# A change to a kernel

A Trainium2 kernel in raw Bass. Each change is traced through the code before it is run; then its result is given, and at the end why.

## The inputs

The reference program's inputs, by name, type and shape:

~~~text
L0_attn_x: float32 [2, 1024, 128]
L0_attn_Wq: float32 [128, 128]
L0_attn_bq: float32 [128]
L0_attn_Wk: float32 [128, 128]
L0_attn_bk: float32 [128]
L0_attn_Wv: float32 [128, 128]
L0_attn_bv: float32 [128]
L0_ffn_router_w: float32 [8, 128]
L0_ffn_w1: float32 [8, 128, 512]
L0_ffn_b1: float32 [8, 512]
L0_ffn_w2: float32 [8, 512, 128]
L0_ffn_b2: float32 [8, 128]
L0_c: float32 [2, 128]
L0_wmod: float32 [128, 768]
L1_attn_Wq: float32 [128, 1024]
L1_attn_Wk: float32 [128, 1024]
L1_attn_Wv: float32 [128, 1024]
L1_attn_Wo: float32 [1024, 128]
L1_attn_rel_emb: float32 [32, 16]
L1_ffn_wi: float32 [512, 128]
L1_ffn_bi: float32 [512]
L1_ffn_wo: float32 [128, 512]
L1_ffn_bo: float32 [128]
L1_ffn_lora_A: float32 [8, 16, 128]
L1_ffn_lora_B: float32 [8, 512, 16]
L1_ffn_gate_w: float32 [8, 128]
L1_ffn_gate_b: float32 [8]
L1_c: float32 [2, 128]
L1_wmod: float32 [128, 768]
~~~

## The kernel

This version passes the check below. Parts that the changes do not touch are left out, as marked.

~~~python
from contextlib import ExitStack
import numpy as np
import concourse.bass as bass
from concourse import mybir
F32 = mybir.dt.float32
F32R = mybir.dt.float32r
BF16 = mybir.dt.bfloat16
U32 = mybir.dt.uint32
ALU = mybir.AluOpType
ACT = mybir.ActivationFunctionType
AX = mybir.AxisListType
P = 128
B, S, D = 2, 1024, 128
TB = S // P
NT = B * TB
E = 8
F = 512
FC = F // P
N = B * S
CAP = -(-3 * N // (2 * E))
CT = CAP // P
H, DK = 16, 64
PAIRS = H // 2
R = 16
BUCKETS = 32
EPS = 1e-5
QK_SCALE = float(D) ** -0.5
NEG = -3.0e38
VEC = 2048
STRIP = S + (TB - 1) * P
CK = 512
UNITS = PAIRS * B
TILES = UNITS * TB
GROUPS = TILES // 2
FILLS = TILES // 4
RING = 3
ROWS = 64
def rel_one_hot():
    hot = np.zeros((BUCKETS, VEC), np.float32)
    for col in range(VEC - 1):
        rel = col - (S - 1)
        n = abs(rel)
        if n < 8:
# ... lines 44 to 50 stand in the diff
          L1_attn_Wq, L1_attn_Wk, L1_attn_Wv, L1_attn_Wo, L1_attn_rel_emb,
          L1_ffn_wi, L1_ffn_bi, L1_ffn_wo, L1_ffn_bo, L1_ffn_lora_A, L1_ffn_lora_B,
          L1_ffn_gate_w, L1_ffn_gate_b, L1_c, L1_wmod, out):
    with ExitStack() as ctx:
        ctx.enter_context(nc.allow_non_contiguous_dma(reason="small weight rearrangements"))
        def sb(name, shape, dt=F32):
            return ctx.enter_context(nc.sbuf_tensor(name, shape, dt))
        def ps(name, cols):
            return ctx.enter_context(nc.psum_tensor(name, [P, cols], F32))
        slots_in = nc.dram_tensor("slots_in", (E * CAP + N, D), F32, kind="Internal").ap()
        slots_out = nc.dram_tensor("slots_out", (E * CAP, D), F32, kind="Internal").ap()
        bias_vec = nc.dram_tensor("bias_vec", (H, VEC), F32, kind="Internal")
        x = sb("x", [P, NT, D])
        h_high = sb("h_high", [P, N], F32R)
        h_low = sb("h_low", [P, N], F32R)
        h_parts = (h_high, h_low)
        with nc.sbuf_tensor("arena", [P, 8 * N], F32) as arena:
            pass
        soft = sb("soft", [P, RING, 2, S])
        PTs = sb("PTs", [P, 2, 2, TB, 2 * P])
        ctxs = sb("ctxs", [P, 4, 2 * P])
        w_parts = sb("w_parts", [P, 2, 2, CK], F32R)
        hT = sb("hT", [P, N])
        ident = sb("ident", [P, P])
        mod = sb("mod", [P, 2, B, 4, D])
        modc = sb("modc", [P, 2, 4, B])
        bst = sb("bst", [P, NT, 6])
# ... lines 78 to 96 stand in the diff
        iota8 = st[:, 1, 0:E]
        def part(region, at, n):
            return region[:, at:at + n]
# ... lines 100 to 105 left out
        before = part(arena, 15876, 64).bitcast(BF16)
# ... lines 107 to 112 left out
        flat = strips[:, :, :, :].rearrange("p a h n -> p (a h n)")
        q0T, k0T = part(flat, 0, N), part(flat, N, N)
        v0 = part(flat, 2 * N, N).rearrange("p (t d) -> p t d", t=NT)
# ... lines 116 to 123 left out
        lowrank = [part(h_high, 0, 512), part(h_high, 512, 512)]
        masked = h_low[:, :].rearrange("p (j a n) -> p j a n", j=2, a=2)
        passes = ((0, 0), (1, 0), (0, 1))
        hot_wide = part(flat, 0, 8 * P).rearrange("p (j t d) -> p j t d", j=2, t=4)
        h = probs[:, :, :].rearrange("p a (t d) -> p (a t) d", d=D)
        tmp = probsT[:, :, :, :, :].rearrange("p a h k q -> p (a h k) q")
        tmp1, tmp2 = tmp[:, 0:NT, :], tmp[:, NT:2 * NT, :]
        gates = mod[:, :, :, 0:4:3, :].rearrange("p l b m d -> p (l b) m d")
# ... lines 132 to 137 left out
        rows = V1[0:ROWS, 1, 0, :]
        vec_sb = arena[0:H, 8192:8192 + VEC]
        hot_sb = arena[32:32 + BUCKETS, 8192:8192 + VEC]
# ... lines 141 to 151 stand in the diff
            if name not in sems:
                sems[name] = ctx.enter_context(nc.semaphore("s_" + name))
            return sems[name]
        C_B1, C_BQ, C_BK, C_BI, C_C, C_RW, C_GW, NROWS = 0, 32, 33, 34, 38, 42, 50, 58
        WI, LA, WO, LB = 0, 4, 5, 9
        def bc_rows(ap, n):
# ... lines 158 to 163 stand in the diff
        def out_of(f):
            mine = [g for g in range(f + 1) if (fills0[g][0] == "v") == (fills0[f][0] == "v")]
            return ("v0_out" if fills0[f][0] == "v" else "qk0_out"), len(mine)
        def load_strips(sp, p):
            sp.dma_start(strips[:, p % 2, :, :],
# ... lines 169 to 190 stand in the diff
            kind, q = chunks[c]
            act.wait_ge(ev("proj_full"), 6 * u + c + 1)
            if kind == "v":
                if u >= 2:
# ... lines 195 to 204 stand in the diff
                return
            k = 0 if kind == "q" else 2
            dve.wait_ge(ev("high_out"), 6 * u + c + 1)
            dve.scalar_tensor_tensor(out=qk[u % 2][:, k + 1, q * CK:(q + 1) * CK], in0=chunk_bank(u, c),
# ... lines 209 to 243 stand in the diff
            if i == 0:
                pe.wait_ge(ev("low_out"), 4 * u + 4)
# ... lines 246 to 249 left out
            for k in range(2):
                for m, (qp, kp) in enumerate(((0, 2), (0, 3), (1, 2))):
                    for hd in range(2):
                        mine = slice(hd * DK, hd * DK + DK)
                        ins = pe.matmul(SC[hd][:, k * CK:(k + 1) * CK], qk[u % 2][mine, qp, i * P:(i + 1) * P],
                                        qk[u % 2][mine, kp, k * CK:(k + 1) * CK], start=(m == 0), stop=(m == 2))
# ... lines 256 to 301 stand in the diff
        def pe_slot(pe, n):
            if n + 2 < TILES:
                pe_scores(pe, n + 2)
            if 0 <= n < TILES:
                pe_turn(pe, n, 0)
# ... lines 307 to 341 stand in the diff
            elif what == "turn":
# ... lines 343 to 353 stand in the diff
            dve.wait_ge(ev("scores"), m + 1)
# ... lines 355 to 392 stand in the diff
            sp.dma_start(rows[C_B1:C_B1 + 32, :], L0_ffn_b1.rearrange("e (c f) -> (e c) f", c=FC)).then_inc(ev("ld_rows"), 16)
            sp.dma_start(rows[C_BQ:C_BQ + 1, :], L0_attn_bq.unsqueeze(0)).then_inc(ev("ld_rows"), 16)
# ... lines 395 to 400 left out
            for b in range(B):
# ... lines 402 to 405 left out
            sp.dma_start(bvb, L0_attn_bv.unsqueeze(0).to_broadcast([P, D])).then_inc(ev("ld_bv"), 16)
# ... lines 407 to 411 left out
            sp.dma_start(b2b, L0_ffn_b2.unsqueeze(0).to_broadcast([P, E, D])).then_inc(ev("ld_b2"), 16)
# ... lines 413 to 424 left out
            for half in range(2):
                at = half * E * CT // 2
                sp.dma_start(slot_rows[:, at:at + E * CT // 2, :],
                             slots_in[at * P:(at + E * CT // 2) * P, :].rearrange("(t p) d -> p t d", p=P)).then_inc(ev("slots_loaded%d" % half), 16)
            for e in range(E):
                sp.wait_ge(ev("expert_out"), e + 1)
# ... lines 431 to 437 stand in the diff
                    load_strips(sp, p + 1)
            sp.dma_start(raw[:, WI:WI + FC, :], L1_ffn_wi.rearrange("(c p) d -> p c d", p=P)).then_inc(ev("ld_ffn"), 16)
# ... lines 440 to 444 left out
            sp.dma_start(bob, L1_ffn_bo.unsqueeze(0).to_broadcast([P, D])).then_inc(ev("ld_ffn"), 16)
# ... lines 446 to 454 left out
        def _(pool):
            steps = [0]
            def link(ins):
                steps[0] += 1
                ins.then_inc(ev("pool_step"), 1)
                pool.wait_ge(ev("pool_step"), steps[0])
# ... lines 461 to 480 left out
            for b in range(B):
                pool.tensor_tensor(wog[:, b, :, :], woall[:, :, :], bc_tiles(mod[:, 1, b, 0, :], PAIRS), ALU.mult).then_inc(ev("wog_ready"), 1)
            for b in range(B):
                pool.wait_ge(ev("h_ready"), 4 + 2 * b + 2)
                link(pool.tensor_tensor(tmp2[:, tiles(b), :], h[:, tiles(b), :], bc_tiles(mod[:, 0, b, 2, :], TB), ALU.mult))
                link(pool.tensor_tensor(tmp2[:, tiles(b), :], tmp2[:, tiles(b), :], bc_tiles(mod[:, 0, b, 1, :], TB), ALU.add))
            pool.wait_ge(ev("slots_zeroed"), 16)
            pool.wait_ge(ev("slot_numbers"), 1)
# ... lines 489 to 520 stand in the diff
                link(pool.tensor_copy(w_parts[:, w, 0, :], full))
                pool.tensor_tensor(w_parts[:, w, 1, :], full, w_parts[:, w, 0, :].bitcast(F32),
                                   ALU.subtract).then_inc(ev("ffn_w_split"), 1)
            for k in range(4):
                pool.wait_ge(ev("hT_ready"), 12 + k + 1)
                at = slice(k * 512, (k + 1) * 512)
                link(pool.tensor_copy(h_ffn[0][:, at], hT[:, at]))
                pool.tensor_tensor(h_ffn[1][:, at], hT[:, at], h_ffn[0][:, at].bitcast(F32),
                                   ALU.subtract).then_inc(ev("ffn_h_split"), 1)
        @block.scalar
        def _(act):
            act.wait_ge(ev("rows_turned"), 1)
            act.copy(cols[:, 0:NROWS], MI[:, 0:NROWS]).then_inc(ev("cols_ready"), 1)
            act.wait_ge(ev("cols_ready"), 1)
            act.activation(siluT, cols[:, C_C:C_C + 4], ACT.Exp, scale=-1.0).then_inc(ev("silu_exp"), 1)
            act.wait_ge(ev("w0_turned"), 1)
            act.copy(w0T.rearrange("p w d -> p (w d)"), SC[0][:, 0:384]).then_inc(ev("w0T_ready"), 1)
            def norm_roots(n, batches=(0, 1)):
                for b in batches:
                    act.wait_ge(ev("var_ready"), 2 * n + b + 1)
                    act.activation(st[:, 3, tiles(b)], st[:, 2, tiles(b)], ACT.Sqrt).then_inc(ev("root_ready"), 1)
            def norm_out(n, batches=(0, 1)):
                layer, m = n // 2, 2 * (n % 2)
                if n == 0:
# ... lines 545 to 556 stand in the diff
                act.copy(mod[:, k // 2, k % 2, :, :].rearrange("p m d -> p (m d)"), four_sc[k]).then_inc(ev("mod_copied"), 1)
            norm_out(0)
            for k in range(4):
                act.wait_ge(ev("vec_full"), k + 1)
                act.mul(vec_sb[:, k * 512:(k + 1) * 512], four[k][0:H, :], -1.0).then_inc(ev("vec_ready"), 1)
            act.wait_ge(ev("gates_ready"), 1)
            n_qk = 0
            for f, (kind, b, half) in enumerate(fills0):
                if kind == "v":
                    continue
                act.wait_ge(ev("proj0_full"), f + 1)
                dst, col = (q0T, C_BQ) if kind == "q" else (k0T, C_BK)
                act.activation(dst[:, b * S + half * 512:b * S + half * 512 + 512], four[f % 4], ACT.Identity,
                               bias=cols[:, col:col + 1]).then_inc(ev("qk0_out"), 1)
                n_qk += 1
            for i in range(NT + 2):
                if i < NT:
                    w = (i % TB + 1) * P
                    act.wait_ge(ev("nmax0"), i + 1)
# ... lines 576 to 582 stand in the diff
                    act.wait_ge(ev("pt0A_full"), j + 1)
                    if j >= 4:
                        act.wait_ge(ev("pv0"), j - 3)
                    act.copy(tmp[:, (j % 4) * TB:(j % 4) * TB + m, :].rearrange("p k q -> p (k q)"),
                             PT[0][:, 0:m * P]).then_inc(ev("pt0A_out"), 1)
            for b in range(B):
                norm_roots(1, (b,))
# ... lines 590 to 592 left out
            for k in range(0, 6, 2):
                act.wait_ge(ev("slots_turned"), k + 1)
                act.copy(slotT[:, k * 512:(k + 1) * 512], four[k % 4]).then_inc(ev("slotT_act"), 1)
            for e in range(E):
                for c in range(FC):
# ... lines 598 to 600 left out
                    act.activation(gelu[:, e % 2, c, 0:CAP], four_sc[c][:, 0:CAP], ACT.Gelu,
                                   bias=cols[:, e * FC + c:e * FC + c + 1]).then_inc(ev("gelu_out"), 1)
            norm_roots(2, (0,))
            norm_out(2, (0,))
            for c in range(6):
                act_chunk(act, 0, c)
# ... lines 607 to 613 stand in the diff
            norm_roots(3, (1,))
            norm_out(3, (1,))
            act.wait_ge(ev("logits_shifted"), 2)
            act.activation(rt[:, 1, :, :], rt[:, 0, :, :], ACT.Exp).then_inc(ev("router_exp"), 1)
            for k in range(4):
# ... lines 619 to 621 left out
                act.copy(lowrank[0], MI[:, :]).then_inc(ev("low_ready"), 1)
                for j in range(2):
                    for c in range(FC):
# ... lines 625 to 628 left out
                        act.activation(act_r[:, j, c, :], four_sc[n % 4], ACT.Relu,
                                       bias=cols[:, C_BI + c:C_BI + c + 1]).then_inc(ev("relu_out"), 1)
        @block.vector
        def _(dve):
            steps = [0]
            def link(ins):
                steps[0] += 1
                ins.then_inc(ev("dve_step"), 1)
                dve.wait_ge(ev("dve_step"), steps[0])
            tt, ts, red = dve.tensor_tensor, dve.tensor_scalar, dve.tensor_reduce
            dve.wait_ge(ev("silu_exp"), 1)
            link(ts(siluT, siluT, 1.0, None, ALU.add))
            link(dve.reciprocal(siluT, siluT))
            tt(siluT, siluT, cols[:, C_C:C_C + 4], ALU.mult).then_inc(ev("silu_ready"), 1)
            def norm_variance(n, b):
# ... lines 644 to 646 left out
                ts(st[:, 2, tiles(b)], mv[:, tiles(b), 1], EPS, None, ALU.add).then_inc(ev("var_ready"), 1)
            def norm_stats(n, batches=(0, 1)):
                for b in batches:
# ... lines 650 to 656 stand in the diff
                    norm_variance(n, b)
            def norm_rows(n, batches=(0, 1)):
                for b in batches:
# ... lines 660 to 662 left out
                    link(dve.reciprocal(st[:, 4, tiles(b)], root))
                    link(tt(st[:, 4, tiles(b)], st[:, 4, tiles(b)], var, ALU.mult))
                    link(tt(st[:, 4, tiles(b)], st[:, 4, tiles(b)], root, ALU.add))
                    link(ts(st[:, 4, tiles(b)], st[:, 4, tiles(b)], 0.5, None, ALU.mult))
                    link(dve.reciprocal(st[:, 5, tiles(b)], st[:, 4, tiles(b)]))
                    for t in range(b * TB, b * TB + TB):
                        ins = ts(h[:, t, :], x[:, t, :], mv[:, t, 0:1], st[:, 5, t:t + 1], ALU.subtract, ALU.mult)
# ... lines 670 to 674 left out
            view = MI[:, 64:64 + 16].rearrange("p (l m b) -> p l m b", l=2, m=4)
            dve.tensor_copy(modc[:, :, 0:4:2, :], view[:, :, 0:4:2, :]).then_inc(ev("modc_ready"), 1)
            ts(modc[:, :, 1:4:2, :], view[:, :, 1:4:2, :], 1.0, None, ALU.add).then_inc(ev("modc_ready"), 1)
# ... lines 678 to 684 left out
            ts(mod[:, 0, :, 2, :], mod[:, 0, :, 2, :], 1.0, None, ALU.add).then_inc(ev("gates_ready"), 1)
            dve.wait_ge(ev("gates_ready"), 1)
            dve.wait_ge(ev("ld_bv"), 16)
            for f, (kind, b, half) in enumerate(fills0):
# ... lines 689 to 691 left out
                t0 = b * TB + 4 * half
                tt(v0[:, t0:t0 + 4, :], four[f % 4].rearrange("p (t d) -> p t d", d=D), bc_tiles(bvb, 4),
                   ALU.add).then_inc(ev("v0_out"), 1)
            dve.wait_ge(ev("consts"), 8)
            for i in range(NT + 4):
                if i < NT:
                    w = (i % TB + 1) * P
                    dve.wait_ge(ev("scores0"), i + 1)
                    link(tt(SC[i % 2][:, w - P:w], SC[i % 2][:, w - P:w], causal, ALU.add))
                    link(red(st[:, 6, i:i + 1], SC[i % 2][:, 0:w], AX.X, ALU.max))
                    ts(nmax[:, i % 4:i % 4 + 1], st[:, 6, i:i + 1], -QK_SCALE, None, ALU.mult).then_inc(ev("nmax0"), 1)
                if 2 <= i < NT + 2:
# ... lines 704 to 706 left out
                    if m > 0:
                        if j >= 4:
                            dve.wait_ge(ev("pv0"), j - 3)
                        dve.tensor_copy(tmp[:, (j % 4) * TB + 4:(j % 4) * TB + 4 + m, :].rearrange("p k q -> p (k q)"),
                                        PT[1][:, 0:m * P]).then_inc(ev("pt0B_out"), 1)
# ... lines 712 to 720 stand in the diff
                    dve.wait_ge(ev("att0_out"), j + 1)
                if i == TB + 4:
# ... lines 723 to 726 left out
            def router_probs(n):
                lg = MI[:, 0:NT * E].rearrange("p (t e) -> p t e", e=E)
                dve.wait_ge(ev("logits_full"), n + 1)
                if n == 1:
                    dve.wait_ge(ev("ld_ffn"), 16 * 9)
                    link(tt(rt[:, 0, :, :], lg, bc_tiles(gbb, NT), ALU.add))
# ... lines 733 to 735 left out
                tt(rt[:, 0, :, :], rt[:, 0, :, :], bc_rows(st[:, 7, :], E), ALU.subtract).then_inc(ev("logits_shifted"), 1)
                dve.wait_ge(ev("router_exp"), n + 1)
                link(red(st[:, 6, :], rt[:, 1, :, :], AX.X, ALU.add))
                link(dve.reciprocal(st[:, 6, :], st[:, 6, :]))
# ... lines 740 to 761 left out
            tt(slot_g, st[:, 4, :], st[:, 5, :], ALU.add).then_inc(ev("slot_numbers"), 1)
            for k in range(1, 6, 2):
                dve.wait_ge(ev("slots_turned"), k + 1)
                dve.tensor_copy(slotT[:, k * 512:(k + 1) * 512], four[k % 4]).then_inc(ev("slotT_dve"), 1)
            dve.wait_ge(ev("ld_b2"), 16)
            for e in range(E):
                dve.wait_ge(ev("expert_full"), e + 1)
                tt(slot_rows[:, e * CT:(e + 1) * CT, :], PT[e % 2][:, 0:CAP].rearrange("p (t d) -> p t d", d=D),
                   bc_tiles(b2b[:, e, :], CT), ALU.add).then_inc(ev("expert_out"), 1)
            for b in range(B):
                for q in (2 * b, 2 * b + 1):
                    quarter = slice(4 * q, 4 * q + 4)
                    dve.wait_ge(ev("gathered%d" % q), 16 * 4)
                    for t in range(4 * q, 4 * q + 4):
                        ins = dve.scalar_tensor_tensor(out=tmp1[:, t, :], in0=tmp1[:, t, :], scalar=st[:, 7, t:t + 1],
                                                       in1=mod[:, 0, b, 3, :], op0=ALU.mult, op1=ALU.mult)
                    link(ins)
                    ins = tt(x[:, quarter, :], x[:, quarter, :], tmp1[:, quarter, :], ALU.add)
# ... lines 780 to 787 left out
            for c in range(3):
                dve_chunk(dve, 0, c)
# ... lines 790 to 796 stand in the diff
                    norm_rows(3, (0,))
            norm_stats(3, (1,))
# ... lines 799 to 801 left out
            link(dve.scalar_tensor_tensor(out=rt[:, 0, :, :], in0=rt[:, 2, :, :], scalar=-2.0, in1=rt[:, 0, :, :],
                                          op0=ALU.mult, op1=ALU.add))
            first_max(st[:, 5, :], rt[:, 3, :, :])
            link(tt(rt[:, 3, :, :], rt[:, 3, :, :], rt[:, 2, :, :], ALU.subtract))
            ts(st[:, 4, :], st[:, 5, :], 1.0, None, ALU.mult).then_inc(ev("hot2_ready"), 1)
            dve.wait_ge(ev("hot2_ready"), 1)
            link(tt(st[:, 7, :], st[:, 7, :], st[:, 5, :], ALU.add))
            def write_out(k):
                dve.wait_ge(ev("y_full"), k + 1)
                y = h[:, 4 * k:4 * k + 4, :]
                dve.scalar_tensor_tensor(out=y, in0=bc_tiles(bob, 4), scalar=2.0,
                                         in1=CX[:, :].rearrange("p (t d) -> p t d", d=D), op0=ALU.mult, op1=ALU.add).then_inc(ev("y_out"), 1)
# ... lines 814 to 818 left out
                tt(x[:, 4 * k:4 * k + 4, :], x[:, 4 * k:4 * k + 4, :], y, ALU.add).then_inc(ev("y_ready"), 1)
# ... lines 820 to 824 left out
            for k in range(4):
                dve.wait_ge(ev("low_ready"), k + 1)
                tt(lowrank[1], MI[:, :], lowrank[0].bitcast(F32), ALU.subtract).then_inc(ev("low_split"), 1)
                dve.wait_ge(ev("low_split"), k + 1)
                for j in range(2):
# ... lines 830 to 833 left out
                    tt(masked[:, j, 1, :], PT[j][:, :], lowrank[1].bitcast(F32), ALU.mult).then_inc(ev("masked"), 1)
# ... lines 835 to 838 left out
                for c in range(FC):
                    dve.wait_ge(ev("relu_out"), 8 * k + FC + c + 1)
                    tt(act_r[:, 0, c, :], act_r[:, 0, c, :], act_r[:, 1, c, :], ALU.add).then_inc(ev("hidden_sum"), 1)
            write_out(3)
        @block.tensor
        def _(pe):
# ... lines 845 to 850 left out
            pe.transpose(MI[:, 0:NROWS], rows[0:NROWS, :], ident[0:NROWS, 0:NROWS]).then_inc(ev("rows_turned"), 1)
# ... lines 852 to 864 left out
            for layer in range(2):
                for n, m in enumerate((0, 1, 3, 4)):
                    at = 64 + layer * 8 + n * 2
# ... lines 868 to 883 left out
            for k in range(4):
                mm(four[k][0:H, :], rel_sb, hot_sb[:, k * 512:(k + 1) * 512], start=True, stop=True).then_inc(ev("vec_full"), 1)
            pe.wait_ge(ev("vec_ready"), 4)
            for f, (kind, b, half) in enumerate(fills0):
# ... lines 888 to 890 left out
                pe.wait_ge(ev("hT_ready"), 2 * b + half + 1)
                at = b * S + half * 512
# ... lines 893 to 901 left out
            for i in range(NT + 3):
                if i < NT:
                    b, w = i // TB, (i % TB + 1) * P
                    if i >= 2:
                        pe.wait_ge(ev("exp0"), i - 1)
# ... lines 907 to 911 left out
                if 2 <= i < NT + 2:
                    j = i - 2
                    pe.wait_ge(ev("exp0"), j + 1)
# ... lines 915 to 958 left out
            ins = mm(MI[:, P:2 * P], before, hot1b[:, 1:, :].rearrange("p t e -> p (t e)"), start=False, stop=True,
                     skip_group_check=True)
# ... lines 961 to 977 left out
            for e in range(E + 1):
# ... lines 979 to 984 left out
                if e >= 1:
# ... lines 986 to 989 left out
                    for t in range(CT):
                        for c in range(FC):
                            ins = mm(PT[d % 2][:, t * P:(t + 1) * P], gelu[:, d % 2, c, t * P:(t + 1) * P], w2[:, d, c, :],
# ... lines 993 to 996 left out
            keep_clock(four_sc[3], 24)
            norm(2, (0,))
            pe.wait_ge(ev("h_split"), 2)
# ... lines 1000 to 1002 left out
            pe.wait_ge(ev("h_split"), 4)
            pe.wait_ge(ev("wog_ready"), 2)
            for n in range(-2, TILES + 3):
# ... lines 1006 to 1012 stand in the diff
                for c in range(FC):
                    if k >= 1:
                        pe.wait_ge(ev("relu_out"), 8 * k - 3 + c)
                    for n, (wp, hp) in enumerate(passes):
                        mm(four_sc[c], w_parts[:, 0, wp, c * P:(c + 1) * P], h_ffn[hp][:, k * 512:(k + 1) * 512],
                           start=(n == 0), stop=False, skip_group_check=True)
# ... lines 1019 to 1021 left out
            def choices(k):
                if k >= 1:
                    pe.wait_ge(ev("low_split"), k)
                mm(MI[:, :], wT[:, LA, :], hT[:, k * 512:(k + 1) * 512], start=True, stop=True).then_inc(ev("low_full"), 1)
                for j in range(2):
                    if k == 0 and j == 0:
                        keep_clock(CX, 10)
# ... lines 1029 to 1077 left out
~~~

## The check

Each version is built for the chip and then run in the instruction-level simulator with its race detector on. The run must end, and the outputs must be finite and agree with the reference within bounds. A version can fail by a data race, a semaphore race, a deadlock, NaN or inf, wrong values, a read of memory that it has not written, or a refusal by the build. The simulator fills memory that was never written with NaN and refuses most reads of bytes that still belong to an earlier tile. The race detector takes semaphore waits and drains, with what follows from them, as order. Queue order serves between TensorE's matmuls and transposes, except in the row-tile case below; on another engine it does not order a compute instruction's write after an earlier compute instruction's read, whatever the distance. It also counts as data races, when nothing orders them, two engines on one PSUM bank and 32-partition quadrant, reads included; two matmuls from different row tiles of one tiling mode into one bank and quadrant; and two Pool instructions in which different Q7 cores both read or both write the same 16 partitions, the cores being counted from each operand's start partition. A wait on an engine's compute instruction covers its earlier compute instructions. Most reads of SBUF or PSUM bytes last written under another tensor's name are refused, padding included.

## Change 1, to the kernel above

~~~diff
--- before.py
+++ after.py
@@ -44,7 +44,7 @@
             bucket = n
         else:
             bucket = min(8 + (n * n // 64).bit_length() - 1, 15)
-        hot[bucket + (16 if rel > 0 else 0), col] = 1.0
+        hot[bucket + (16 if rel > 0 else 0), VEC - 2 - col] = 1.0
     return hot
 def build(nc, rel_hot, L0_attn_x, L0_attn_Wq, L0_attn_bq, L0_attn_Wk, L0_attn_bk, L0_attn_Wv, L0_attn_bv,
           L0_ffn_router_w, L0_ffn_w1, L0_ffn_b1, L0_ffn_w2, L0_ffn_b2, L0_c, L0_wmod,
@@ -78,19 +78,21 @@
         mv = sb("mv", [P, NT, 2])
         cols = sb("cols", [P, ROWS])
         probs = sb("probs", [P, 2, S])
+        raw_qk = sb("raw_qk", [P, 2, CK])
+        wo_out = sb("wo_out", [P, 2, 2, 2, D])
         qk0 = sb("qk0", [P, 4, S], F32R)
         with nc.sbuf_tensor("probsT", [P, 2, 2, TB, P], F32) as probsT:
             pass
         qk1 = sb("qk1", [P, 4, S], F32R)
         qk = (qk0, qk1)
         V1 = sb("V1", [P, 2, TB, P])
-        wpair = sb("wpair", [P, 3, P])
-        wsplit = sb("wsplit", [P, 2, 2, P], F32R)
+        wpair = sb("wpair", [P, 2, 3, P])
+        wsplit = sb("wsplit", [P, 2, 2, 2, P], F32R)
         strips = sb("strips", [P, 2, 2, STRIP])
         Rsb = sb("Rsb", [P, 1, P])
         nmax = sb("nmax", [P, 2 * RING])
-        rsum = sb("rsum", [P, 8])
-        rinv = sb("rinv", [P, 2 * RING])
+        rsum = sb("rsum", [P, 2, 8])
+        rinv = sb("rinv", [P, 2, 8])
         woall = sb("woall", [P, PAIRS, D])
         wog = sb("wog", [P, B, PAIRS, D])
         st = sb("st", [P, 8, NT])
@@ -141,11 +143,12 @@
         rel_sb = arena[32:32 + BUCKETS, 8192 + VEC:8192 + VEC + H]
         zero_rows = part(arena, 11264, E * CAP)
         SC = [ps("SC0", 2 * 512), ps("SC1", 2 * 512)]
-        PT = [ps("PTA", 512), ps("PTB", 512)]
+        PTW = ps("PT", 2 * 512)
+        PT = [PTW[:, 0:512], PTW[:, 512:1024]]
         CX = ps("CX", 512)
         MI = ps("MI", 512)
         CX0 = [CX[:, 0:P], MI[:, 0:P]]
-        four = [PT[0][:, :], PT[1][:, :], CX[:, :], MI[:, :]]
+        four = [PT[0], PT[1], CX[:, :], MI[:, :]]
         four_sc = [SC[0][:, 0:512], SC[0][:, 512:1024], SC[1][:, 0:512], SC[1][:, 512:1024]]
         sems = {}
         def ev(name):
@@ -158,6 +161,8 @@
             return ap.unsqueeze(2).to_broadcast([ap.shape[0], ap.shape[1], n])
         def bc_tiles(ap, n):
             return ap.unsqueeze(1).to_broadcast([ap.shape[0], n, ap.shape[1]])
+        def reversed_block(k):
+            return 2 * (k // 2) + 1 - k % 2
         def tiles(b):
             return slice(b * TB, (b + 1) * TB)
         fills0 = [(kind, b, half) for b in range(B) for kind in "qkv" for half in range(2)]
@@ -169,22 +174,21 @@
                          bass.AP(bias_vec, p * (2 * VEC), [[1, P], [VEC, 2], [1, STRIP]])).then_inc(ev("strips%d" % (p % 2)), 16)
         def load_weights(sp, p):
             for n, w in enumerate((L1_attn_Wq, L1_attn_Wk, L1_attn_Wv)):
-                sp.dma_start(wpair[:, n, :], w[:, bass.ts(p, P)]).then_inc(ev("ld_pair"), 16)
+                sp.dma_start(wpair[:, p % 2, n, :], w[:, bass.ts(p, P)]).then_inc(ev("ld_pair"), 16)
         chunks = [("q", 0), ("k", 0), ("q", 1), ("k", 1), ("v", 0), ("v", 1)]
+        chunk_slots = (0, 1, 2, 3, 5, 7)
+        turn_slots = (0, 1, 3, 5)
         def middle(n):
             u, i = n // TB, n % TB
-            if n < 0:
-                return "none", 0, 0
-            if n >= TILES:
-                return ("wo", FILLS - 1, 0) if n == TILES + 2 else ("none", 0, 0)
-            if u == UNITS - 1:
-                return {0: ("turn", 0, 0), 1: ("turn", 1, 0), 2: ("wo", FILLS - 3, 0), 3: ("turn", 2, 0), 4: ("turn", 3, 0),
-                        7: ("wo", FILLS - 2, 0)}.get(i, ("none", 0, 0))
-            if i < 6:
-                return "chunk", u + 1, i
-            if i == 6:
-                return ("wo", 2 * u - 1, 0) if u else ("none", 0, 0)
-            return "wo", 2 * u, 0
+            if 0 <= u < UNITS - 1 and i in chunk_slots:
+                return "chunk", u + 1, chunk_slots.index(i)
+            if u == UNITS - 1 and i in turn_slots:
+                return "turn", turn_slots.index(i), 0
+            return "none", 0, 0
+        def chunks_until(n):
+            return 6 * min(n // TB + 1, UNITS) + (sum(1 for i in chunk_slots if i <= n % TB) if n // TB < UNITS - 1 else 0)
+        def turns_until(n):
+            return sum(1 for i in turn_slots if (UNITS - 1) * TB + i <= n)
         def chunk_bank(u, c):
             return four[c % 4] if u == 0 else MI[:, :]
         def act_chunk(act, u, c):
@@ -195,10 +199,13 @@
                     act.wait_ge(ev("pv_done"), 4 * (u - 1))
                 act.copy(V1[:, u % 2, 4 * q:4 * q + 4, :].rearrange("p t d -> p (t d)"), chunk_bank(u, c)).then_inc(ev("high_out"), 1)
                 return
-            if u >= 2:
-                act.wait_ge(ev("scores"), 2 * TB * (u - 1))
-            act.mul(qk[u % 2][:, 0 if kind == "q" else 2, q * CK:(q + 1) * CK], chunk_bank(u, c),
-                    -1.0 if kind == "q" else 1.0).then_inc(ev("high_out"), 1)
+            sign = -1.0 if kind == "q" else 1.0
+            if u == 0:
+                act.mul(qk[0][:, 0 if kind == "q" else 2, q * CK:(q + 1) * CK], chunk_bank(u, c), sign).then_inc(ev("high_out"), 1)
+                return
+            if 4 * u + c >= 6:
+                act.wait_ge(ev("low_out"), 4 * u + c - 1)
+            act.mul(raw_qk[:, c % 2, :], chunk_bank(u, c), sign).then_inc(ev("high_out"), 1)
         def dve_chunk(dve, u, c):
             kind, q = chunks[c]
             if kind == "v":
@@ -209,35 +216,44 @@
                                      scalar=-1.0 if kind == "q" else 1.0,
                                      in1=qk[u % 2][:, k, q * CK:(q + 1) * CK].bitcast(F32),
                                      op0=ALU.mult, op1=ALU.subtract).then_inc(ev("low_out"), 1)
+        def pool_chunk(pool, u, c):
+            kind, q = chunks[c]
+            if kind == "v":
+                return
+            k = 0 if kind == "q" else 2
+            at = slice(q * CK, (q + 1) * CK)
+            pool.wait_ge(ev("high_out"), 6 * u + c + 1)
+            if u >= 2:
+                pool.wait_ge(ev("scores"), 2 * TB * (u - 1))
+            pool.tensor_copy(qk[u % 2][:, k, at], raw_qk[:, c % 2, :]).then_inc(ev("qk_high"), 1)
+            pool.wait_ge(ev("qk_high"), 4 * (u - 1) + c + 1)
+            pool.tensor_tensor(qk[u % 2][:, k + 1, at], raw_qk[:, c % 2, :], qk[u % 2][:, k, at].bitcast(F32),
+                               ALU.subtract).then_inc(ev("low_out"), 1)
         def pe_chunk(pe, u, c):
             kind, q = chunks[c]
-            b = u % B
+            b, p = u % B, u // B
             if c == 0 and b == 0:
-                pe.wait_ge(ev("w_split"), u // B + 1)
+                pe.wait_ge(ev("w_split"), p + 1)
             bank = chunk_bank(u, c)
             if u == 0:
                 if c >= 4:
                     pe.wait_ge(ev("low_out"), c - 3)
-            elif c == 0:
-                pe.wait_ge(ev("low_out"), 4 * u)
-                pe.wait_ge(ev("high_out"), 6 * u)
-                if u >= 2:
-                    pe.wait_ge(ev("x_added"), 2 * (u - 2) + 1)
-            elif chunks[c - 1][0] != "v":
-                pe.wait_ge(ev("low_out"), 4 * u + c)
             else:
+                n = (u - 1) * TB + chunk_slots[c]
+                if u == 1 and c == 0:
+                    pe.wait_ge(ev("low_out"), 4)
                 pe.wait_ge(ev("high_out"), 6 * u + c)
-            at = b * S + q * CK
+                if n >= 5:
+                    pe.wait_ge(ev("woB_out"), (n - 5) // 2 + 1)
             if kind == "v":
                 for t in range(4):
-                    ins = pe.matmul(bank[:, t * P:(t + 1) * P], hT[:, at + t * P:at + (t + 1) * P], wpair[:, 2, :],
-                                    start=True, stop=True)
+                    ins = pe.matmul(bank[:, t * P:(t + 1) * P], hT[:, b * S + (4 * q + t) * P:b * S + (4 * q + t + 1) * P], wpair[:, p % 2, 2, :], start=True, stop=True)
             else:
                 for n, (hp, wp) in enumerate(((0, 0), (1, 0), (0, 1))):
-                    rhs = h_parts[hp][:, at:at + CK]
+                    rhs = h_parts[hp][:, b * S + q * CK:b * S + (q + 1) * CK]
                     if kind == "q":
-                        rhs = bass.AP(h_parts[hp], at + P - 1, [[N, P], [P, CK // P], [-1, P]])
-                    ins = pe.matmul(bank, wsplit[:, wp, "qk".index(kind), :], rhs, start=(n == 0), stop=(n == 2))
+                        rhs = bass.AP(h_parts[hp], b * S + S - 1 - q * CK, [[N, P], [-1, CK]])
+                    ins = pe.matmul(bank, wsplit[:, p % 2, wp, "qk".index(kind), :], rhs, start=(n == 0), stop=(n == 2))
             ins.then_inc(ev("proj_full"), 1)
         def pe_scores(pe, n):
             u, i = n // TB, n % TB
@@ -256,46 +272,60 @@
                         if k == 1 and m == 2:
                             ins.then_inc(ev("scores"), 1)
         def pe_turn(pe, n, hd):
-            m = 2 * n + hd
-            if m == 0:
+            if n == 0 and hd == 0:
                 pe.wait_ge(ev("high_out"), 6)
-            pe.wait_ge(ev("scaled"), m + 1)
-            for half in range(2):
-                pe.wait_ge(ev("ptA_out" if half == 0 else "ptB_out"), m)
-                for t in range(4 * half, 4 * half + 4):
-                    ins = pe.transpose(PT[half][:, (t % 4) * P:(t % 4 + 1) * P], soft[:, n % RING, hd, t * P:(t + 1) * P],
-                                       ident[:, :])
-                ins.then_inc(ev("ptA_full" if half == 0 else "ptB_full"), 1)
+            pe.wait_ge(ev("exp_done"), 2 * n + hd + 1)
+            if hd == 0:
+                if n >= 1:
+                    pe.wait_ge(ev("ptB_out"), n)
+            else:
+                pe.wait_ge(ev("ptA_out"), n + 1)
+            for t in range(TB):
+                for r in range(2):
+                    mine = slice(r * DK, r * DK + DK)
+                    ins = pe.transpose(PT[r][:, t * DK:(t + 1) * DK], soft[mine, n % RING, hd, t * P:(t + 1) * P],
+                                       ident[mine, mine])
+                    if t == TB - 1:
+                        ins.then_inc(ev("ptA_full" if hd == 0 else "ptB_full"), 1)
         def pe_values(pe, g, half):
-            pe.wait_ge(ev("ptA_out" if half == 0 else "ptB_out"), 4 * g + 4)
             if half == 0:
+                pe.wait_ge(ev("ptA_out"), 2 * g + 2)
+                pe.wait_ge(ev("ptB_out"), 2 * g + 2)
                 pe.wait_ge(ev("ctx_out"), g)
+            else:
+                pe.wait_ge(ev("woA_out"), g)
             vb = g // 4 % 2
             for t in range(4 * half, 4 * half + 4):
                 for hd in range(2):
                     ins = pe.matmul(CX[hd * DK:(hd + 1) * DK, 0:2 * P], V1[:, vb, t, hd * DK:(hd + 1) * DK],
                                     PTs[:, g % 2, hd, t, :], start=(t == 0), stop=(t == TB - 1))
-            if half == 1:
-                ins.then_inc(ev("pv_done"), 1)
-        def pe_wo(pe, k):
-            u = k // 2
-            pe.wait_ge(ev("ctx_out"), 2 * k + 2)
-            pe.wait_ge(ev("x_added"), k)
-            pe.wait_ge(ev("high_out"), 6 * min(u + 2, UNITS))
-            if k >= FILLS - 2:
-                pe.wait_ge(ev("wT_ready"), 4)
-            for t in range(4):
-                ins = pe.matmul(MI[:, t * P:(t + 1) * P], ctxs[:, (2 * k + t // 2) % 4, (t % 2) * P:(t % 2 + 1) * P],
-                                wog[:, u % B, u // B, :], start=True, stop=True)
-            ins.then_inc(ev("wo_full"), 1)
+                    if half == 1 and t == TB - 1:
+                        ins.then_inc(ev("pv_done"), 1)
+        def pe_wo(pe, g):
+            u = g // 4
+            n = 2 * g + 4
+            pe.wait_ge(ev("ctx_out"), g + 1)
+            if g >= 1:
+                pe.wait_ge(ev("woB_out"), g)
+            pe.wait_ge(ev("high_out"), chunks_until(n))
+            if turns_until(n):
+                pe.wait_ge(ev("wT_ready"), turns_until(n))
+            for t in range(2):
+                for hd in range(2):
+                    mine = slice(hd * DK, hd * DK + DK)
+                    dst = CX[:, (2 + t) * P:(3 + t) * P] if hd == 0 else MI[:, t * P:(t + 1) * P]
+                    ins = pe.matmul(dst, ctxs[mine, g % 4, t * P:(t + 1) * P], wog[mine, u % B, u // B, :],
+                                    start=(hd == 1 or (g == GROUPS - 1 and t == 0)), stop=True, skip_group_check=True)
+                    if t == 1:
+                        ins.then_inc(ev("woA_full" if hd == 0 else "woB_full"), 1)
         def pe_weights(pe, j):
+            n = (UNITS - 1) * TB + turn_slots[j]
             if j == 0:
                 pe.wait_ge(ev("ld_ffn"), 16 * 9)
-                pe.wait_ge(ev("x_added"), FILLS - 3)
+                pe.wait_ge(ev("high_out"), 6 * UNITS)
             else:
                 pe.wait_ge(ev("wT_ready"), j)
-            if j == 2:
-                pe.wait_ge(ev("x_added"), FILLS - 2)
+            pe.wait_ge(ev("woB_out"), (n - 5) // 2 + 1)
             for w in range(4 * j, min(4 * j + 4, 13)):
                 ins = pe.transpose(MI[:, (w % 4) * P:(w % 4 + 1) * P], raw[:, w, :], ident[:, :])
             ins.then_inc(ev("ffn_turned"), 1)
@@ -307,35 +337,36 @@
             what, a, c = middle(n)
             if what == "chunk":
                 pe_chunk(pe, a, c)
-            elif what == "wo":
-                pe_wo(pe, a)
             elif what == "turn":
                 pe_weights(pe, a)
+            if 2 <= n < TILES + 2:
+                pe_values(pe, (n - 2) // 2, n % 2)
             if 0 <= n < TILES:
                 pe_turn(pe, n, 1)
-            if 2 <= n < TILES + 2:
-                pe_values(pe, (n - 2) // 2, n % 2)
-        def act_turned(act, n, hd):
-            act.wait_ge(ev("ptA_full"), 2 * n + hd + 1)
+            if n >= 4 and n % 2 == 0:
+                pe_wo(pe, (n - 4) // 2)
+        def turned_in(hd):
+            return PTW[:, :].rearrange("p (r t q) -> p r t q", r=2, t=TB)
+        def turned_out(n, hd):
+            dst = PTs[:, n // 2 % 2, hd, :, (n % 2) * P:(n % 2 + 1) * P]
+            return dst.rearrange("p t (r q) -> p r t q", r=2)
+        def act_turned(act, n):
+            act.wait_ge(ev("ptA_full"), 2 * n + 2)
             if n >= 4:
                 act.wait_ge(ev("pv_done"), n // 2 - 1)
-            act.copy(PTs[:, n // 2 % 2, hd, 0:4, (n % 2) * P:(n % 2 + 1) * P],
-                     PT[0][:, :].rearrange("p (t q) -> p t q", t=4)).then_inc(ev("ptA_out"), 1)
+            act.copy(turned_out(n, 0), turned_in(0)).then_inc(ev("ptA_out"), 1)
         def act_exp(act, n, hd):
             j = 2 * (n % RING) + hd
             act.wait_ge(ev("nmax_done"), 2 * n + hd + 1)
+            if n >= 8:
+                act.wait_ge(ev("rinv_done"), (n - 8) // 2 + 1)
             act.activation(soft[:, n % RING, hd, :], soft[:, n % RING, hd, :], ACT.Exp, bias=nmax[:, j:j + 1],
-                           scale=-1.0, accum_out=rsum[:, j:j + 1]).then_inc(ev("exp_done"), 1)
+                           scale=-1.0, accum_out=rsum[:, hd, n % 8:n % 8 + 1]).then_inc(ev("exp_done"), 1)
         def act_slot(act, n):
-            if n >= 4 and n % 2 == 0:
-                g = (n - 4) // 2
-                act.wait_ge(ev("pv_done"), g + 1)
-                if g >= 4:
-                    act.wait_ge(ev("wo_full"), (g - 4) // 2 + 1)
-                act.copy(ctxs[:, g % 4, :].rearrange("p (t q) -> p t q", t=2),
-                         bass.AP(CX, P - 1, [[512, P], [P, 2], [-1, P]])).then_inc(ev("ctx_out"), 1)
             if 0 <= n < TILES:
-                act_turned(act, n, 0)
+                act_turned(act, n)
+            if n + 2 < TILES:
+                act_exp(act, n + 2, 0)
             what, a, c = middle(n)
             if what == "chunk":
                 act_chunk(act, a, c)
@@ -343,11 +374,15 @@
                 act.wait_ge(ev("ffn_turned"), a + 1)
                 w = min(4, 13 - 4 * a)
                 act.copy(wT[:, 4 * a:4 * a + w, :].rearrange("p w d -> p (w d)"), MI[:, 0:w * P]).then_inc(ev("wT_ready"), 1)
-            if 0 <= n < TILES:
-                act_turned(act, n, 1)
             if n + 2 < TILES:
-                act_exp(act, n + 2, 0)
                 act_exp(act, n + 2, 1)
+            if n >= 3 and n % 2 == 1:
+                g = (n - 3) // 2
+                act.wait_ge(ev("pv_done"), 2 * g + 2)
+                if g >= 4:
+                    act.wait_ge(ev("woA_full"), g - 3)
+                    act.wait_ge(ev("woB_full"), g - 3)
+                act.copy(ctxs[:, g % 4, :], CX[:, 0:2 * P]).then_inc(ev("ctx_out"), 1)
         def dve_biased(dve, n, hd):
             u, i = n // TB, n % TB
             m, j = 2 * n + hd, 2 * (n % RING) + hd
@@ -355,38 +390,59 @@
             if n % (B * TB) == 0:
                 dve.wait_ge(ev("strips%d" % (u // B % 2)), 16 * (u // B // 2 + 1))
             if n >= RING:
-                dve.wait_ge(ev("ptB_full"), m - 2 * RING + 1)
-            at = (TB - 1 - i) * P
-            dve.tensor_tensor_reduce(soft[:, n % RING, hd, :], SC[hd][:, :], strips[:, u // B % 2, hd, at:at + S], 1.0, 3.4e38,
+                dve.wait_ge(ev("ptA_full" if hd == 0 else "ptB_full"), 2 * (n - RING) + 2)
+            dve.tensor_tensor_reduce(soft[:, n % RING, hd, :], SC[hd][:, :], strips[:, u // B % 2, hd, i * P:i * P + S], 1.0, 3.4e38,
                                      ALU.add, ALU.min, nmax[:, j:j + 1]).then_inc(ev("nmax_done"), 1)
-        def dve_turned(dve, n, hd):
-            dve.wait_ge(ev("ptB_full"), 2 * n + hd + 1)
+        def dve_turned(dve, n):
+            dve.wait_ge(ev("ptB_full"), 2 * n + 2)
             if n >= 4:
                 dve.wait_ge(ev("pv_done"), n // 2 - 1)
-            dve.tensor_copy(PTs[:, n // 2 % 2, hd, 4:8, (n % 2) * P:(n % 2 + 1) * P],
-                            PT[1][:, :].rearrange("p (t q) -> p t q", t=4)).then_inc(ev("ptB_out"), 1)
+            dve.tensor_copy(turned_out(n, 1), turned_in(1)).then_inc(ev("ptB_out"), 1)
+        def dve_wo(dve, g):
+            if g >= 2:
+                dve.wait_ge(ev("x_added"), g - 1)
+            dve.wait_ge(ev("rinv_done"), g + 1)
+            for hd, bank in ((1, MI[:, 0:2 * P]), (0, CX[:, 2 * P:4 * P])):
+                dve.wait_ge(ev("woA_full" if hd == 0 else "woB_full"), g + 1)
+                dve.tensor_tensor(wo_out[:, g % 2, hd, :, :], bank.rearrange("p (t d) -> p t d", d=D),
+                                  bc_rows(rinv[:, hd, 2 * g % 8:2 * g % 8 + 2], D),
+                                  ALU.mult).then_inc(ev("woA_out" if hd == 0 else "woB_out"), 1)
         def dve_slot(dve, n):
-            if 0 <= n + 1 < TILES:
-                j = 2 * ((n + 1) % RING)
-                dve.wait_ge(ev("exp_done"), 2 * (n + 2))
-                dve.reciprocal(rinv[:, j:j + 2], rsum[:, j:j + 2]).then_inc(ev("rinv_done"), 1)
+            if n >= 5 and n % 2 == 1:
+                dve_wo(dve, (n - 5) // 2)
             if n + 2 < TILES:
                 dve_biased(dve, n + 2, 0)
+                dve_biased(dve, n + 2, 1)
+            if n >= 4 and n % 2 == 0:
+                g = (n - 4) // 2
+                dve.wait_ge(ev("exp_done"), 4 * g + 4)
+                if g >= 4:
+                    dve.wait_ge(ev("woA_out"), g - 3)
+                dve.reciprocal(rinv[:, :, 2 * g % 8:2 * g % 8 + 2], rsum[:, :, 2 * g % 8:2 * g % 8 + 2]).then_inc(ev("rinv_done"), 1)
             if 0 <= n < TILES:
-                dve_turned(dve, n, 0)
-            if n + 2 < TILES:
-                dve_biased(dve, n + 2, 1)
-            if 0 <= n < TILES:
-                dve_turned(dve, n, 1)
+                dve_turned(dve, n)
+        def pool_add(pool, g):
+            u = g // 4
+            t0 = u % B * TB + 2 * (g % 4)
+            pool.wait_ge(ev("woB_out"), g + 1)
+            pool.tensor_tensor(x[:, t0:t0 + 2, :], x[:, t0:t0 + 2, :], wo_out[:, g % 2, 1, :, :], ALU.add).then_inc(ev("x_half"), 1)
+            pool.wait_ge(ev("x_half"), g + 1)
+            pool.wait_ge(ev("woA_out"), g + 1)
+            pool.tensor_tensor(x[:, t0:t0 + 2, :], x[:, t0:t0 + 2, :], wo_out[:, g % 2, 0, :, :], ALU.add).then_inc(ev("x_added"), 1)
+        def pool_split(pool, p):
+            pool.wait_ge(ev("ld_pair"), 48 * p + 48)
+            pool.tensor_copy(wsplit[:, p % 2, 0, :, :], wpair[:, p % 2, 0:2, :]).then_inc(ev("w_high"), 1)
+            pool.wait_ge(ev("w_high"), p + 1)
+            pool.tensor_tensor(wsplit[:, p % 2, 1, :, :], wpair[:, p % 2, 0:2, :], wsplit[:, p % 2, 0, :, :].bitcast(F32),
+                               ALU.subtract).then_inc(ev("w_split"), 1)
+        def pool_slot(pool, n):
+            if n >= 5 and n % 2 == 1:
+                pool_add(pool, (n - 5) // 2)
             what, a, c = middle(n)
             if what == "chunk":
-                dve_chunk(dve, a, c)
-            elif what == "wo":
-                u = a // 2
-                t0 = u % B * TB + 4 * (a % 2)
-                dve.wait_ge(ev("wo_full"), a + 1)
-                dve.tensor_tensor(x[:, t0:t0 + 4, :], x[:, t0:t0 + 4, :], MI[:, :].rearrange("p (t d) -> p t d", d=D),
-                                  ALU.add).then_inc(ev("x_added"), 1)
+                pool_chunk(pool, a, c)
+            if n % (B * TB) == 4 and n // (B * TB) + 1 < PAIRS:
+                pool_split(pool, n // (B * TB) + 1)
         block = ctx.enter_context(nc.Block())
         @block.sync
         def _(sp):
@@ -431,7 +487,8 @@
                 sp.dma_start(slots_out[e * CAP:(e + 1) * CAP, :].rearrange("(t p) d -> p t d", p=P),
                              slot_rows[:, e * CT:(e + 1) * CT, :]).then_inc(ev("slots_stored"), 16)
             for p in range(1, PAIRS):
-                sp.wait_ge(ev("proj_full"), 12 * p)
+                if p >= 2:
+                    sp.wait_ge(ev("proj_full"), 12 * (p - 1))
                 load_weights(sp, p)
                 sp.wait_ge(ev("nmax_done"), 2 * B * TB * p)
                 if p + 1 < PAIRS:
@@ -489,32 +546,17 @@
             for t in range(NT):
                 pool.indirect_dma_start(slots_in, bass.IndirectOffsetOnAxis(ap=slot_s[:, t:t + 1], axis=0),
                                         tmp2[:, t, :], None).then_inc(ev("scattered"), 16)
-            pool.wait_ge(ev("ld_pair"), 48)
-            pool.tensor_copy(wsplit[:, 0, :, :], wpair[:, 0:2, :]).then_inc(ev("w_high"), 1)
-            pool.wait_ge(ev("w_high"), 1)
-            pool.tensor_tensor(wsplit[:, 1, :, :], wpair[:, 0:2, :], wsplit[:, 0, :, :].bitcast(F32),
-                               ALU.subtract).then_inc(ev("w_split"), 1)
+            pool_split(pool, 0)
             pool.wait_ge(ev("slots_stored"), 16 * E)
             for t in range(NT):
                 pool.indirect_dma_start(tmp1[:, t, :], None, slots_out,
                                         bass.IndirectOffsetOnAxis(ap=slot_g[:, t:t + 1], axis=0)).then_inc(ev("gathered%d" % (t // 4)), 16)
             for k in range(4):
                 pool.wait_ge(ev("h_high"), k + 1)
-                pool.tensor_tensor(h_low[:, k * 512:(k + 1) * 512], hT[:, k * 512:(k + 1) * 512], h_high[:, k * 512:(k + 1) * 512].bitcast(F32),
-                                   ALU.subtract).then_inc(ev("h_split"), 1)
-            for n in range(TILES):
-                pool.wait_ge(ev("rinv_done"), n + 1)
-                for hd in range(2):
-                    j = 2 * (n % RING) + hd
-                    pool.tensor_scalar(soft[:, n % RING, hd, :], soft[:, n % RING, hd, :], rinv[:, j:j + 1], None,
-                                       ALU.mult).then_inc(ev("scaled"), 1)
-                if n % (B * TB) == TB - 1 and n // (B * TB) + 1 < PAIRS:
-                    p = n // (B * TB) + 1
-                    pool.wait_ge(ev("ld_pair"), 48 * p + 48)
-                    pool.tensor_copy(wsplit[:, 0, :, :], wpair[:, 0:2, :]).then_inc(ev("w_high"), 1)
-                    pool.wait_ge(ev("w_high"), p + 1)
-                    pool.tensor_tensor(wsplit[:, 1, :, :], wpair[:, 0:2, :], wsplit[:, 0, :, :].bitcast(F32),
-                                       ALU.subtract).then_inc(ev("w_split"), 1)
+                at = slice(reversed_block(k) * 512, (reversed_block(k) + 1) * 512)
+                pool.tensor_tensor(h_low[:, at], hT[:, at], h_high[:, at].bitcast(F32), ALU.subtract).then_inc(ev("h_split"), 1)
+            for n in range(-2, TILES + 4):
+                pool_slot(pool, n)
             pool.wait_ge(ev("wT_ready"), 4)
             for w, at in enumerate((WI, LB)):
                 full = wT[:, at:at + FC, :].rearrange("p c d -> p (c d)")
@@ -545,12 +587,16 @@
                     act.wait_ge(ev("modc_ready"), 2)
                 for k in [2 * b + half for b in batches for half in range(2)]:
                     act.wait_ge(ev("h_turned"), 4 * n + k + 1)
-                    act.activation(hT[:, k * 512:(k + 1) * 512], four_sc[k], ACT.Identity,
+                    dst = hT[:, k * 512:(k + 1) * 512]
+                    if n == 2:
+                        dst = bass.AP(hT, reversed_block(k) * 512 + 511, [[N, P], [-1, 512]])
+                    act.activation(dst, four_sc[k], ACT.Identity,
                                    scale=modc[:, layer, m + 1, k // 2:k // 2 + 1],
                                    bias=modc[:, layer, m, k // 2:k // 2 + 1]).then_inc(ev("hT_ready"), 1)
                     if n == 2:
                         act.wait_ge(ev("hT_ready"), 4 * n + k + 1)
-                        act.copy(h_high[:, k * 512:(k + 1) * 512], hT[:, k * 512:(k + 1) * 512]).then_inc(ev("h_high"), 1)
+                        at = slice(reversed_block(k) * 512, (reversed_block(k) + 1) * 512)
+                        act.copy(h_high[:, at], hT[:, at]).then_inc(ev("h_high"), 1)
             norm_roots(0)
             for k in range(4):
                 act.wait_ge(ev("mod_full"), k + 1)
@@ -576,7 +622,7 @@
                     if i >= 2:
                         act.wait_ge(ev("pt0B_full"), i - 1)
                     act.activation(probs[:, i % 2, 0:w], SC[i % 2][:, 0:w], ACT.Exp, bias=nmax[:, i % 4:i % 4 + 1],
-                                   scale=QK_SCALE, accum_out=rsum[:, i % 8:i % 8 + 1]).then_inc(ev("exp0"), 1)
+                                   scale=QK_SCALE, accum_out=rsum[:, 0, i % 8:i % 8 + 1]).then_inc(ev("exp0"), 1)
                 if i >= 2:
                     j = i - 2
                     m = min(j % TB + 1, 4)
@@ -607,7 +653,7 @@
                 if c == 0:
                     norm_roots(2, (1,))
             norm_out(2, (1,))
-            for n in range(-2, TILES + 3):
+            for n in range(-2, TILES + 2):
                 act_slot(act, n)
             norm_roots(3, (0,))
             norm_out(3, (0,))
@@ -650,7 +696,7 @@
                     if n == 0:
                         dve.wait_ge(ev("ld_x%d" % b), 16)
                     if n == 3:
-                        dve.wait_ge(ev("x_added"), FILLS - 2 + 2 * b)
+                        dve.wait_ge(ev("x_added"), GROUPS - 4 + 4 * b)
                     for t in range(b * TB, b * TB + TB):
                         ins = dve.bn_stats(bst[:, t, :], x[:, t, :])
                     link(ins)
@@ -712,9 +758,9 @@
                 if i >= 4:
                     j = i - 4
                     dve.wait_ge(ev("pv0"), j + 1)
-                    link(dve.reciprocal(rinv[:, j % 4:j % 4 + 1], rsum[:, j % 8:j % 8 + 1]))
+                    link(dve.reciprocal(rinv[:, 0, j % 4:j % 4 + 1], rsum[:, 0, j % 8:j % 8 + 1]))
                     link(dve.scalar_tensor_tensor(out=Rsb[:, 0, :], in0=CX0[j % 2],
-                                                  scalar=rinv[:, j % 4:j % 4 + 1], in1=mod[:, 0, j // TB, 0, :],
+                                                  scalar=rinv[:, 0, j % 4:j % 4 + 1], in1=mod[:, 0, j // TB, 0, :],
                                                   op0=ALU.mult, op1=ALU.mult))
                     ins = tt(x[:, j, :], x[:, j, :], Rsb[:, 0, :], ALU.add)
                     ins.then_inc(ev("att0_out"), 1)
@@ -790,7 +836,7 @@
             norm_rows(2, (1,))
             for c in range(3, 6):
                 dve_chunk(dve, 0, c)
-            for n in range(-2, TILES + 3):
+            for n in range(-2, TILES + 4):
                 dve_slot(dve, n)
                 if n == TILES - 1:
                     norm_stats(3, (0,))
@@ -1006,7 +1052,7 @@
                 pe_slot(pe, n)
             for b in range(B):
                 norm(3, (b,))
-                pe.wait_ge(ev("x_added"), FILLS)
+                pe.wait_ge(ev("x_added"), GROUPS)
                 logits(1, C_GW, (b,))
             def base(k):
                 pe.wait_ge(ev("ffn_h_split"), k + 1)
~~~

### Trace

1. Inventory, in the diff's order.
   - `rel_one_hot`: column becomes `VEC - 2 - col`.
   - Buffers: new `raw_qk`, `wo_out`; doubled `wpair`, `wsplit`; reshaped `rsum`, `rinv`.
   - PSUM: one two-bank `PTW` replaces PTA and PTB.
   - `reversed_block`, `load_weights` by `p % 2`, new slot tables.
   - Chunks: ACT writes `raw_qk`, Pool makes both qk parts; semaphores `high_out`, `qk_high`, `low_out`.
   - `pe_turn`: 64-row transposes into `PT[r]`; `pe_values` incs `pv_done` twice per group; `pe_wo` writes CX columns 256:512 and MI.
   - ACT, DVE and Pool slots are rewritten; normalisation moves after the output projection.
   - SP: the first `proj_full` wait goes. Layer-0 `rsum`/`rinv` indices, `x_added` targets and loop ends change.

2. Sizes of the new buffers per partition. `raw_qk` is 2*512*4 = 4096. `wo_out` is 2*2*2*128*4 = 4096. `wpair` goes from 1536 to 3072 and `wsplit` from 2048 to 4096. `rsum` goes from 32 to 64 and `rinv` from 24 to 64. Growth is 4096 + 4096 + 1536 + 2048 + 32 + 40 = 11848 bytes. This is not small, and every allocation is printed, so a sum can be formed.

3. The sum for the new version, in bytes per partition.
   - `x`, `h_high`, `h_low`: 3*8192 = 24576.
   - `soft` 3*2*1024*4 = 24576, running 49152. `PTs` 2*2*8*256*4 = 32768, running 81920. `ctxs` 4096, 86016. `w_parts` 8192, 94208. `hT` 8192, 102400.
   - `ident` 512, `mod` 8192, `modc` 64, `bst` 384, `mv` 128, `cols` 256: 111936.
   - `probs` 8192: 120128. `raw_qk` and `wo_out` 8192: 128320. `qk0` and `qk1` 32768: 161088. `V1` 8192: 169280.
   - `wpair` 3072, `wsplit` 4096: 176448. `strips` 2*2*1920*4 = 30720: 207168.
   - `Rsb` 512, `nmax` 24, `rsum` 64, `rinv` 64: 207832. `woall` 4096, `wog` 8192, `st` 512: 220632.

4. Is anything counted that shares space? `arena` and `probsT` are each opened and closed by `with ...: pass`, so later tensors lie over them, and neither is in the sum. Everything counted is entered in `ctx` through `sb` and lives to the end, so nothing counted is released. The old total by the same method is 220632 - 11848 = 208784.

5. What is the limit? The Trainium skill's SBUF page gives 224 KiB active per partition, less 16 KiB of DMA-descriptor scratch, leaving about 208 KiB. The old 208784 fits with about 4,000 to spare. The new 220632 is about 7,800 over. The kernel issues Pool indirect DMAs, so it uses that scratch, and no printed line shrinks it. Padding only adds. The new set does not fit unless the reservation is smaller than stated.

6. PSUM: SC0 and SC1 take four banks, PT two, CX one, MI one: eight, as before. No refusal there.

7. `pv_done` now rises by 2 per group, yet `act_turned` and `dve_turned` wait only `n // 2 - 1`. At n=4 that is 1, which group 0's hd 0 matmul meets. Is `PTs[:, 0, 1]` still being read? DVE also waits `ptB_full` 10, from `pe_turn(4, 1)`, issued after slot 3's values. Matmuls complete in program order, so that read is covered. ACT's `ptA_full` 10 comes from slot 4, also after slot 3. For V1, unit u-2's last values are in slot 8(u-1)+1, and `proj_full` of a v chunk comes from slot 8(u-1)+5 or later. Covered as well.

8. CX bank. `pe_values(g+1, 0)` waits `ctx_out` g+1 and clears the bits of all four quadrants. `pe_wo(g)` then writes columns 256:512 with `start=False`, so it overwrites. `pe_values(g+1, 1)` waits `woA_out` g+1, so DVE's read is over. For g=63 in slot 130 no values precede it, and the `t == 0` matmul starts instead. The values are right and no two engines overlap there.

9. Turns: row tile r writes only `PT[r]`. hd 0 waits `ptB_out` n; hd 1 waits `ptA_out` n+1. `soft[mine]` of [64,128] with `ident[mine, mine]` gives [128,64], which is legal. The output view `p r t q` matches the columns `t*DK` in each bank.

10. `raw_qk`: (u,c) waits `low_out` 4u+c-1. At u=2, c=0 that is 7, the count after (1,2), the last user of slot 0. `qk_high` 4(u-1)+c+1 counts Pool's copies exactly. DVE's four `low_out` increments are waited on by PE before chunk (1,0), so the change of incrementer is ordered.

11. `wo_out`: DVE's g waits `x_added` g-1, so g-2 has been added. `rinv` for g waits `woA_out` g-3, so g-4 has been read. `rsum` at n waits `rinv_done` (n-8)//2+1, covering tile n-8. These rings hold.

12. SP: `if p >= 2` drops the wait in front of `load_weights(sp, 1)`. Formerly `proj_full` 12 implied that `w_split` 1, and so Pool's `ld_pair` 48 wait, had passed. Now the last printed wait is `expert_out` 8. Pool's scatters come before `pool_split(0)` and its gathers after it, so expert work does not imply that Pool passed the wait. Pair 1's increments, on the same `ld_pair`, could then help meet 48: the DMA page says completion is not FIFO per issuing engine and that two DMAs in flight sharing one semaphore can release a wait early. The lines around pair 0's load are left out, so an ordering there is not excluded; on the printed lines this is a likely semaphore race. For p=2, `nmax_done` 32 implies DVE passed slot 9's `x_added` 1, which follows Pool's slot 4 split, so that load is ordered.

13. Weighing. The space total exceeds the stated usable SBUF by about 7,800 bytes on every schedule, and it is met while tensors are being allocated, before any detector runs. The `ld_pair` sharing of step 12 comes second and would show only if the allocator accepted the tensors. The forecast is a refusal by the build for lack of SBUF space. What remains uncertain is whether the builder's reservation really is the full 16 KiB.

Verdict before the run: the build refuses it (chance of passing: 17 in 100).

### Result

The version deadlocked.

~~~text
DeadlockException: Deadlock detected!
simulate(): machine quiescent with 50 timeline(s) still parked — deadlock:
  core 0 I-14902: parked on SemWait { wait: SyncWait { sync_type: semaphore, id: 150, ant_name: Some("s_woA_out"), wait_mode: sem_ge_imm, wait_value: Some(63), wait_reg: None }, receive_overhead_ns: 29 }
  core 0 I-155: parked on SemWait { wait: SyncWait { sync_type: semaphore, id: 129, ant_name: Some("s_y_ready"), wait_mode: sem_ge_imm, wait_value: Some(1), wait_reg: None }, receive_overhead_ns: 0 }
  core 0 I-2914: parked on SemWait { wait: SyncWait { sync_type: semaphore, id: 186, ant_name: Some("s_pv_done"), wait_mode: sem_ge_imm, wait_value: Some(128), wait_reg: None }, receive_overhead_ns: 4 }
  core 0 I-5361: parked on SemWait { wait: SyncWait { sync_type: semaphore, id: 163, ant_name: Some("s_root_ready"), wait_mode: sem_ge_imm, wait_value: Some(7), wait_reg: None }, receive_overhead_ns: 7 }
[cut]
~~~

## Trying a fix

The printed part of the message has one wait for s_woA_out 63, one for s_pv_done 128 and one for s_root_ready 7; the rest is cut. They form a ring. ACT slot 129 waits for pv_done 2*63+2 = 128, which PE's pe_values(63, 1) gives. That waits for woA_out 63, from dve_wo(62) in DVE slot 129. DVE has stopped after slot 127: `if n == TILES - 1:` enters norm_rows(3, (0,)), whose root_ready 2*3+0+1 = 7 comes from ACT's norm_roots(3, (0,)), after ACT's loop. The change set it off with pe_values' new woA_out wait, which guards the shared CX bank and must stay. The layer norm therefore has to follow DVE slot 129. No other printed DVE slot is followed by such a wait.

~~~diff
--- before.py
+++ after.py
@@ -839,5 +839,5 @@
             for n in range(-2, TILES + 4):
                 dve_slot(dve, n)
-                if n == TILES - 1:
+                if n == TILES + 1:
                     norm_stats(3, (0,))
                     norm_rows(3, (0,))
~~~

DVE then gives woA_out 63 and woB_out 63 before the norm. PE finishes slot 129, ACT gets pv_done 128 and leaves its loop, and root_ready 7 arrives. PE slot 130 needs only ctx_out 64 and woB_out 63, so dve_wo(63) in slot 131 can run. Counts and space are unchanged. The main risk is a second fault: pair 1's load shares ld_pair with pair 0 without a printed order, and late races may have been hidden. Chance of passing: 72 in 100.

The patched version passed the check.

The run confirms that the ring was the fault and that the move cures it; it was not run on a chip. The patch places batch 0's norm behind DVE slots 128 and 129 in DVE's program order. "has to follow DVE slot 129" is too strong: issuing the root in ACT before its slot 129 also breaks the ring. "the rest is cut" overlooks the printed y_ready 1; "needs only" omits high_out 96 and wT_ready 4.

## Why change 1 failed

The rule comes from the code: an engine issues in program order, so work queued behind a parked wait cannot run until that wait passes, and waits that form a ring through such work never pass. In the earlier kernel `pe_values` waited only for `ctx_out` and the turned copies, and nothing that ACT needed in its tail came from DVE after slot 127. The same semaphore waits would hang a chip (not run).

The trace in hindsight. Step 8 quoted the deciding wait, "`pe_values(g+1, 1)` waits `woA_out` g+1", and closed it as an ordering of the read. It never asked whether DVE can reach that increment at g = 62. No step walked the tail, slots 127 to 129, though the DVE loop hunk prints `if n == TILES - 1:` with `norm_stats`, and the ACT hunk prints `norm_roots(3, (0,))` after its loop.

Steps 5 and 13 pointed to a build refusal that did not come. The sum of 220632 bytes recounts correctly and exceeds the about 208 KiB that the Trainium skill's SBUF page gives as usable. Yet the build accepted it. It lies 8744 bytes under the active 229376. Both steps named the builder's reservation as uncertain, yet step 13 rested the forecast on the full 16 KiB being withheld.

Step 12's suspected `ld_pair` race stands unchanged in the patched version, and the check raised nothing there. Whether a chip is safe stays open, since pair 0's load is not printed.

To carry over. When a change makes one engine's software-pipelined loop wait on a slot of another engine's loop, walk the last slots together with any code placed inside or just after each engine's loop, and look for a wait whose increment is queued behind the loop tail.
